# A change to a kernel

A Trainium2 kernel in Tile for eight cores. Each change is traced through the code before it is run; then its result is given, and at the end why.

## The inputs

From the reference program:

~~~python
kernel_name = 'mk_seq_preln_d1_jaxref_r8_94be7d'
_drawn_inputs = setup_float32
def setup_float32(seed: int=0):
    np.random.seed(seed)
    _w = jnp.asarray
    def _L0_attn_setup():
        import jax, jax.numpy as jnp
        import numpy as np
        D_MODEL = 128
        NUM_HEADS = 16
        DEPTH = D_MODEL // NUM_HEADS
        def _split_heads(t, B, S):
            return t.reshape(B, S, NUM_HEADS, DEPTH).transpose(0, 2, 1, 3)
        key = jax.random.key(0)
        ks = jax.random.split(key, 5)
        B, S = (2, 256)
        scale = 1.0 / np.sqrt(D_MODEL)
        return {'x': jax.random.normal(ks[0], (B, S, D_MODEL), dtype=jnp.float32), 'wq': jax.random.normal(ks[1], (D_MODEL, D_MODEL), dtype=jnp.float32) * scale, 'wk': jax.random.normal(ks[2], (D_MODEL, D_MODEL), dtype=jnp.float32) * scale, 'wv': jax.random.normal(ks[3], (D_MODEL, D_MODEL), dtype=jnp.float32) * scale, 'wo': jax.random.normal(ks[4], (D_MODEL, D_MODEL), dtype=jnp.float32) * scale, 'bo': jnp.zeros((D_MODEL,), dtype=jnp.float32)}
    _L0_attn_in = _L0_attn_setup()
    def _L0_ffn_setup():
        import jax, jax.numpy as jnp
        import numpy as np
        TOP_K = 2
        def _mlp(x, w_fc, w_proj):
            return jnp.square(jax.nn.relu(x @ w_fc.T)) @ w_proj.T
        key = jax.random.key(0)
        ks = jax.random.split(key, 6)
        B, S, D, E = (4, 256, 128, 8)
        d_ff = 4 * D
        x = jax.random.normal(ks[0], (B, S, D), dtype=jnp.float32)
        router_w = jax.random.normal(ks[1], (E, D), dtype=jnp.float32) * 0.02
        w_fc = jax.random.normal(ks[2], (E, d_ff, D), dtype=jnp.float32) * 0.02
        w_proj = jax.random.normal(ks[3], (E, D, d_ff), dtype=jnp.float32) * 0.02
        shared_fc = jax.random.normal(ks[4], (d_ff, D), dtype=jnp.float32) * 0.02
        shared_proj = jax.random.normal(ks[5], (D, d_ff), dtype=jnp.float32) * 0.02
        return {'x': x, 'router_w': router_w, 'w_fc': w_fc, 'w_proj': w_proj, 'shared_fc': shared_fc, 'shared_proj': shared_proj}
    _L0_ffn_in = _L0_ffn_setup()
    _d = {'L0_attn_x': _L0_attn_in['x'], 'L0_attn_wq': _L0_attn_in['wq'], 'L0_attn_wk': _L0_attn_in['wk'], 'L0_attn_wv': _L0_attn_in['wv'], 'L0_attn_wo': _L0_attn_in['wo'], 'L0_attn_bo': _L0_attn_in['bo'], 'L0_ffn_router_w': _L0_ffn_in['router_w'], 'L0_ffn_w_fc': _L0_ffn_in['w_fc'], 'L0_ffn_w_proj': _L0_ffn_in['w_proj'], 'L0_ffn_shared_fc': _L0_ffn_in['shared_fc'], 'L0_ffn_shared_proj': _L0_ffn_in['shared_proj']}
    _x0 = _d['L0_attn_x']
    _d['L0_attn_x'] = jax.random.normal(jax.random.fold_in(jax.random.key(0), 1), (32, 256, 128), dtype=_x0.dtype)
    del _x0
    return _d
def setup_float32(seed=0):
    import zlib
    import numpy as np
    out = dict(_drawn_inputs(seed))
    spreads = {'L0_attn_bo': (0.0, 0.1)}
    factors = {'L0_ffn_router_w': 3.234, 'L0_ffn_w_fc': 3.116, 'L0_ffn_w_proj': 2.854}
    for name, (base, spread) in spreads.items():
        noise = np.random.default_rng([zlib.crc32(name.encode()), seed]).standard_normal(out[name].shape)
        drawn = base * np.exp(spread * noise) if base else spread * noise
        out[name] = jnp.asarray(drawn.astype(out[name].dtype))
    for name, factor in factors.items():
        out[name] = (out[name] * factor).astype(out[name].dtype)
    return out
def setup_inputs():
    return {k: jnp.asarray(v).astype(jnp.bfloat16) for k, v in setup_float32(0).items()}
~~~

## The kernel

This version passes the check below.

~~~python
from concourse import bass, mybir
from concourse.libnrt import PhysicalAddress, get_dma_mask_from_physical, logical_to_physical_core_id
from concourse.masks import make_identity
BF = mybir.dt.bfloat16
F32 = mybir.dt.float32
ACTF = mybir.ActivationFunctionType
ALU = mybir.AluOpType
AX = mybir.AxisListType
NB = 4
D = 128
E = 8
SCALE = 1.0 / (8.0 ** 0.5)
MAX_SCHATTEN = (80.0 * 8.0 ** 0.5 / 128.0) ** 8
def input_shard_spec():
    cores = ("core_a", "core_b", "hbm")
    return {
        "L0_attn_x": (cores, None, None),
        "L0_ffn_w_fc": (cores, None, None),
        "L0_ffn_w_proj": (cores, None, None),
    }
def _rank0_sends(nc, tc, cc, dst, src, sem, out):
    for arm in tc.SwitchCoreId([mybir.EngineType.Pool, mybir.EngineType.SP], n=128):
        me = arm.logical % 8
        base = arm.logical - me
        root = _phys(base)
        if me:
            cc.remote_dma(dst[:, me], src, remote_sem=sem, pid=root.pnc, routing_id=root.rid,
                          dma_engine_mask=_mask(arm.logical, base))
        else:
            total = sum(bin(_mask(base + r, base)).count("1") for r in range(1, 8))
            nc.sync.dma_start(out=out[:, 0], in_=src)
            cc.wait_entry_barrier(synchronizes=[dst[:]])
            cc.wait_inc(sem, total, acquire=[dst[:]])
            nc.sync.dma_start(out=out[:, 1:8], in_=dst[:, 1:8])
class Step:
    def __init__(self, eng, dur=0.0, cols=0, alt=0.0, after=(), sig=None, alloc=(), free=(), lat=0.2, prio=None, rows=128):
        self.eng, self.dur, self.cols, self.alt, self.after, self.sig = eng, dur, cols, alt, after, sig
        self.alloc, self.free, self.lat, self.prio, self.rows = alloc, free, lat, prio, rows
class Task:
    def __init__(self, prio, n, gen):
        self.prio, self.n, self.gen, self.step, self.ready = prio, n, gen, next(gen), 0.0
def _list_schedule(tasks, engines, slots, signals, patience):
    live = [Task(prio, n, gen) for n, (prio, gen) in enumerate(tasks)]
    rings = {k: [0.0] * n for k, n in slots.items()}
    held = {}
    busy = {2: 4096}
    def clock(t):
        w = int(t / 3.4133)
        full = busy.get(w - 1, 0) >= 3060
        return 0.000833 if not full else 0.000513 if busy.get(w - 2, 0) >= 3060 else 0.000417
    while live:
        cands = []
        for task in live:
            st = task.step
            if any(a not in signals for a in st.after):
                continue
            t = max([task.ready] + [signals[a] + st.lat for a in st.after])
            if st.alloc:
                oldest = [rings[k][sum(o == k for o, _ in st.alloc[:m]) - slots[k] + len(rings[k])] for m, (k, _) in enumerate(st.alloc)]
                if None in oldest:
                    continue
                t = max([t] + oldest)
            mine = None
            for k, opt in enumerate(st.eng.split("|")):
                es = opt.split("+")
                start = max([t] + [engines[e] for e in es])
                dur = st.cols * clock(start) if st.cols else (st.alt if k else st.dur)
                if mine is None or start + dur + 0.3 < mine[3] + mine[4]:
                    mine = ((round(start, 1), task.prio if st.prio is None else st.prio, k, task.n), task, es, start, dur)
            cands.append(mine)
        if not cands:
            raise RuntimeError("no step can run: " + str([(t.step.eng, t.step.after, t.step.alloc) for t in live][:6]))
        best = min(cands, key=lambda c: c[0])
        while True:
            better = [c for c in cands if c[0][1] < best[0][1] and set(c[2]) & set(best[2])
                      and c[3] - best[3] < min(patience(c[0][1]), best[4] - 0.05)]
            if not better:
                break
            best = min(better, key=lambda c: c[0][1:])
        _, task, es, start, dur = best
        st, end = task.step, start + dur
        for e in es:
            engines[e] = end
        if st.cols and "PE" in es:
            w = int(start / 3.4133)
            here = min(1.0, ((w + 1) * 3.4133 - start) / (end - start))
            for win, part in ((w, here), (w + 1, 1.0 - here)):
                busy[win] = busy.get(win, 0) + st.cols * part * st.rows / 128
        for k, key in st.alloc:
            held[k, key] = len(rings[k])
            rings[k].append(None)
        for k, key in st.free:
            rings[k][held.pop((k, key))] = end + 0.2
        if st.sig:
            signals[st.sig] = end
        try:
            nxt = task.gen.send(es[0])
            same = set(nxt.eng.split("|")[0].split("+")) & set(es)
            task.step, task.ready = nxt, end + (0.1 if same else nxt.lat)
        except StopIteration:
            live.remove(task)
    return max(engines.values())
def _phys(logical):
    return PhysicalAddress.from_phys(logical_to_physical_core_id(logical))
def _mask(src, dst):
    return get_dma_mask_from_physical(logical_to_physical_core_id(src), logical_to_physical_core_id(dst))
def kernel(tc, ins, outs):
    nc = tc.nc
    x, out = ins["L0_attn_x"], outs[0]
    with (
        tc.sbuf_pool(name="const", bufs=1) as cp,
        tc.sbuf_pool(name="work", bufs=2) as wp,
        tc.sbuf_pool(name="hid", bufs=4) as hp,
        tc.psum_pool(name="big", bufs=5) as pb,
        tc.psum_pool(name="acc", bufs=1) as pa,
        tc.tile_pool(name="dram", bufs=2, space=bass.MemoryType.DRAM) as dp,
    ):
        nc.scalar.preload_act_table_set("natural_log_exp_and_others")
        x_sb = cp.tile([128, NB, 2, D], BF, name="x_sb")
        wts = {}
        for n in ("wq", "wk", "wv", "wo"):
            wts[n] = cp.tile([D, D], BF, name=n)
        bo_b = cp.tile([128, D], BF, name="bo_b")
        rw = cp.tile([E, D], BF, name="rw")
        fc_nat = cp.tile([128, 2, 4, D], BF, name="fc_nat")
        pj_nat = cp.tile([128, 2, 512], BF, name="pj_nat")
        def ldw(eng, n):
            eng.dma_start(out=wts[n][:], in_=ins["L0_attn_" + n][:, :])
        nc.sync.dma_start(out=x_sb[:, 0], in_=x[0].rearrange("(p t) d -> p t d", t=2))
        ldw(nc.scalar, "wk")
        ldw(nc.sync, "wq")
        ldw(nc.scalar, "wv")
        ident = cp.tile([128, 128], BF, name="ident")
        make_identity(nc, ident[:])
        for b in range(1, NB):
            nc.sync.dma_start(out=x_sb[:, b], in_=x[b].rearrange("(p t) d -> p t d", t=2))
        nc.scalar.dma_start(out=fc_nat[:, 0], in_=ins["L0_ffn_w_fc"][0].rearrange("(p c) d -> p c d", c=4))
        nc.scalar.dma_start(out=pj_nat[:, 0], in_=ins["L0_ffn_w_proj"][0])
        nc.sync.dma_start(out=bo_b[:], in_=ins["L0_attn_bo"][None, :].to_broadcast([128, D]))
        ldw(nc.sync, "wo")
        nc.sync.dma_start(out=rw[:], in_=ins["L0_ffn_router_w"][:, :])
        nc.sync.dma_start(out=fc_nat[:, 1], in_=ins["L0_ffn_shared_fc"].rearrange("(p c) d -> p c d", c=4))
        nc.sync.dma_start(out=pj_nat[:, 1], in_=ins["L0_ffn_shared_proj"][:, :])
        eps = cp.tile([128, 1], F32, name="eps")
        nc.gpsimd.memset(eps[:], 1e-5)
        wqp = cp.tile([128, 2, 2, 128], BF, name="wqp")
        wkp = cp.tile([128, 2, 128], BF, name="wkp")
        nc.gpsimd.memset(wqp[:], 0.0)
        nc.gpsimd.memset(wkp[:], 0.0)
        wq4 = wts["wq"][:].rearrange("p (T g j d) -> p T g j d", T=2, g=4, j=2)
        wk4 = wts["wk"][:].rearrange("p (T gj d) -> p T gj d", T=2, d=8)
        wqp4 = wqp[:].rearrange("p T j (g jj d) -> p T j g jj d", g=4, jj=2)
        kbi = cp.tile([128, 1], F32, name="kbi")
        def consts():
            for j in range(2):
                nc.vector.tensor_copy(out=wqp4[:, :, j, :, j, 0:8], in_=wq4[:, :, :, j, :])
            nc.vector.tensor_copy(out=wkp[:].rearrange("p T (gj d) -> p T gj d", d=16)[:, :, :, 0:8], in_=wk4)
            nc.vector.reduce_sum(out=kbi[:], in_=ident[:].rearrange("p (a c) -> p a c", c=16)[:, :, 8], axis=AX.X)
        shift = cp.tile([128, NB, 2, 2, 256], BF, name="shift")
        nc.vector.memset(shift[:, 1:NB], 0.0)
        km = cp.tile([128, 2, 4, (NB - 1) * 256], BF, name="km")
        for b in range(NB - 1):
            nc.gpsimd.memset(km[:, :, :, 256 * b:256 * b + 256], 0.0)
        vm = cp.tile([128, NB, 2, 16, 9], BF, name="vm")
        nc.gpsimd.memset(vm[:, :, :, :, 8:9], 1.0)
        xb = cp.tile([128, NB, 2, D], F32, name="xb")
        rwT = cp.tile([D, E], BF, name="rwT")
        xnT = cp.tile([128, NB, 2, 128], BF, name="xnT")
        kT = cp.tile([128, 2, NB * 256], BF, name="kT")
        qT = cp.tile([128, 2, 2, NB * 256], BF, name="qT")
        wmine = cp.tile([128, 2, 1024], BF, name="wmine")
        wall = cp.tile([128, 8, 1024], BF, name="wall")
        def fcT(e, c):
            return (wmine[:, 1] if e == E else wall[:, e])[:, c * 128:(c + 1) * 128]
        def pjT(e, c):
            return (wmine[:, 1] if e == E else wall[:, e])[:, 512 + c * 128:512 + (c + 1) * 128]
        every = [cp.tile([128, 8, 2 * D], BF, name=f"every{b}") for b in range(NB)]
        def layernorm(src, dst, nt, tag, apply=nc.vector):
            st = wp.tile([128, nt, 6], F32, tag=tag + "st", name="st")
            mv = wp.tile([128, nt, 2], F32, tag=tag + "mv", name="mv")
            for t in range(nt):
                nc.vector.bn_stats(out=st[:, t], in_=src[:, t])
                nc.vector.bn_aggr(out=mv[:, t], in_=st[:, t])
            rs = wp.tile([128, nt], F32, tag=tag + "rs", name="rs")
            nc.scalar.activation(out=rs[:], in_=mv[:, :, 1], func=ACTF.Ln, bias=eps[:])
            nc.scalar.activation(out=rs[:], in_=rs[:], func=ACTF.Exp, scale=-0.5)
            for t in range(nt):
                apply.tensor_scalar(out=dst[:, t], in0=src[:, t], scalar1=mv[:, t, 0:1], scalar2=rs[:, t:t + 1],
                                        op0=ALU.subtract, op1=ALU.mult)
        xns = {}
        def big_tile(name):
            return pb.tile([128, 512], F32, tag="big", name=name)
        def yp_tile(name):
            return pa.tile([128, 512], F32, tag="yp", name=name)
        def pro_ln(b):
            xns[b] = wp.tile([128, 2, D], BF, tag="xn", name="xn", bufs=4)
            layernorm(x_sb[:, b], xns[b], 2, "l1", nc.gpsimd if b > 1 else nc.vector)
        def pro_ln2(b):
            yield Step("DVE", 0.6)
            st = wp.tile([128, 2, 6], F32, tag="l1bst", name="st", bufs=3)
            mv = wp.tile([128, 2, 2], F32, tag="l1bmv", name="mv", bufs=3)
            for t in range(2):
                nc.vector.bn_stats(out=st[:, t], in_=x_sb[:, b, t])
            for t in range(2):
                nc.vector.bn_aggr(out=mv[:, t], in_=st[:, t])
            yield Step("ACT", 0.4, lat=0.4)
            rs = wp.tile([128, 2], F32, tag="l1brs", name="rs", bufs=3)
            nc.scalar.activation(out=rs[:], in_=mv[:, :, 1], func=ACTF.Ln, bias=eps[:])
            nc.scalar.activation(out=rs[:], in_=rs[:], func=ACTF.Exp, scale=-0.5)
            on = yield Step("Pool|DVE", 1.55, alt=0.46, sig=f"xn{b}")
            xns[b] = wp.tile([128, 2, D], BF, tag="xn", name="xn", bufs=4)
            for t in range(2):
                (nc.gpsimd if on == "Pool" else nc.vector).tensor_scalar(out=xns[b][:, t], in0=x_sb[:, b, t], scalar1=mv[:, t, 0:1], scalar2=rs[:, t:t + 1],
                                        op0=ALU.subtract, op1=ALU.mult)
        def pro_t(b0, n):
            yield Step("PE", cols=256 * n, alloc=[("yp", f"t{b0}")], after=[f"xn{b}" for b in range(b0, b0 + n)])
            pp = yp_tile("pp")
            tpv = pp[:].bitcast(BF)
            for b in range(b0, b0 + n):
                for t in range(2):
                    c = 2 * (b - b0) + t
                    nc.tensor.transpose(tpv[:, c * 128:(c + 1) * 128], xns[b][:, t], ident[:])
            yield Step("DVE", 0.2 * n, free=[("yp", f"t{b0}")], sig=f"xnT{b0 + n - 1}")
            nc.vector.tensor_copy(out=xnT[:, b0:b0 + n].rearrange("p b t n -> p (b t n)"), in_=tpv[:, 0:256 * n])
        def xT_of(b):
            return xnT[:, b].rearrange("p t n -> p (t n)")
        def pro_k(b, after):
            yield Step("PE", cols=512, alloc=[("big", f"k{b}")], after=[after])
            kp = big_tile("kp")[:].rearrange("p (T n) -> p T n", T=2)
            for T in range(2):
                nc.tensor.matmul(kp[:, T], lhsT=wkp[:, T], rhs=xT_of(b), start=True, stop=True)
            yield Step("DVE", 0.66, free=[("big", f"k{b}")], sig=f"k{b}")
            nc.vector.tensor_scalar(out=kT[:, :, 256 * b:256 * b + 256], in0=kp, scalar1=kbi[:], scalar2=None, op0=ALU.add)
        def pro_q(b, after):
            for T in range(2):
                yield Step("PE", cols=512, alloc=[("big", f"q{b}{T}")], after=[after], lat=0.0)
                qt = big_tile("qp")[:].rearrange("p (j n) -> p j n", j=2)
                for j in range(2):
                    nc.tensor.matmul(qt[:, j], lhsT=wqp[:, T, j], rhs=xT_of(b), start=True, stop=True)
                to = qT[:, T, :, 256 * b:256 * b + 256]
                if b == 0:
                    on = yield Step("ACT|DVE", 0.478, alt=0.6, free=[("big", f"q{b}{T}")], sig="q0" if T else "q0a")
                    (nc.scalar.copy if on == "ACT" else nc.vector.tensor_copy)(out=to, in_=qt)
                else:
                    yield Step("DVE", 0.6, free=[("big", f"q{b}{T}")], sig=f"q{b}" if T else f"q{b}a")
                    nc.vector.tensor_add(out=to, in0=qt, in1=shift[:, b, T])
        def pro_v(b, after):
            yield Step("PE", cols=256, alloc=[("yp", f"v{b}")], after=[after])
            vp = yp_tile("vp")
            for t in range(2):
                nc.tensor.matmul(vp[:, t * 128:(t + 1) * 128], lhsT=xnT[:, b, t], rhs=wts["wv"][:], start=True, stop=True)
            yield Step("DVE", 0.33, free=[("yp", f"v{b}")], sig=f"v{b}")
            nc.vector.tensor_copy(out=vm[:, b, :, :, 0:8], in_=vp[:, 0:256].rearrange("p (t h d) -> p t h d", t=2, d=8))
        def weights(e):
            pv = pj_nat[:, e].rearrange("p (f c) -> p c f", c=4)
            for half in range(2):
                yield Step("PE", cols=512, alloc=[("yp", f"w{e}{half}")], lat=0.0)
                tpv = yp_tile("tpw")[:].bitcast(BF)
                for c in range(4):
                    nc.tensor.transpose(tpv[:, c * 128:(c + 1) * 128], pv[:, c] if half else fc_nat[:, e, c], ident[:])
                yield Step("DVE", 0.33, free=[("yp", f"w{e}{half}")], sig=f"w{e}" if half else None)
                nc.vector.tensor_copy(out=wmine[:, e, half * 512:half * 512 + 512], in_=tpv[:, 0:512])
            if e == 0:
                yield Step("Pool", 0.5)
                inc = cc.remote_dma_broadcast_einops(wall[:], wmine[:, 0], remote_sem=cc.sems[NB], repeat="R p f -> S p R f")
                yield Step("Pool", 9.0, after=["xn3"], sig="wall")
                cc.wait_inc(cc.sems[NB], inc, acquire=[wall[:]])
        def router_w():
            yield Step("PE", cols=32, alloc=[("yp", "r")])
            rpv = yp_tile("rps")[:].bitcast(BF)
            nc.tensor.transpose(rpv[:, 0:E], rw[:], ident[0:E, 0:E])
            yield Step("DVE", 0.07, free=[("yp", "r")], sig="rwT")
            nc.vector.tensor_copy(out=rwT[:], in_=rpv[:, 0:E])
        P_tiles = {}
        done = []
        scs = {}
        def scores(b, i, g, sp=None):
            T, kt = i // 2, i % 2
            if sp is None:
                sp = scs[b, i, g] = big_tile("sp")
            spv = sp[:].rearrange("p (j q) -> p j q", j=2)
            qs = slice(b * 256, (b + 1) * 256)
            if b == 0:
                r = slice(32 * g, 32 * g + 32)
                nc.tensor.matmul(spv, lhsT=kT[r, T, kt * 128:kt * 128 + 128], rhs=qT[r, T, :, qs],
                                 start=True, stop=True, tile_position=(32 * g, 0))
            else:
                c = (b - 1) * 256 + kt * 128
                nc.tensor.matmul(spv, lhsT=km[:, T, g, c:c + 128], rhs=qT[:, T, :, qs], start=True, stop=True)
        def exps(b, i, g, sp=None):
            T, kt = i // 2, i % 2
            if sp is None:
                sp = scs.pop((b, i, g))
                done.append((b, i, g))
            if b not in P_tiles:
                P_tiles[b] = wp.tile([128, 2, 16, 256], BF, tag="P", name="P", bufs=3)
            h0 = 8 * T + 2 * g
            nc.scalar.activation(out=P_tiles[b][:, kt, h0:h0 + 2].rearrange("p h q -> p (h q)"), in_=sp[:], func=ACTF.Exp, scale=SCALE)
        x1s, ctxs, cTs, x2s, xn2s, sqs, ffn_in, hss = {}, {}, {}, {}, {}, {}, {}, {}
        chain = {}
        def attend(b, i, gp):
            keys = [("big", f"s{b}.{i}.{gp}.{gg}") for gg in range(2)]
            yield Step("PE", cols=1024 if b else 620, rows=128 if b else 32, prio=SCP[b], alloc=keys + [("sc", f"{b}.{i}.{gp}")], after=[f"km{b}" if b else "k0", f"q{b}" if i > 1 else f"q{b}a"] + ([f"ctx{b - 3}"] if b >= 3 else []))
            for gg in range(2):
                scores(b, i, 2 * gp + gg)
            for gg in range(2):
                yield Step("ACT", 0.478, free=keys[gg:gg + 1] + ([("sc", f"{b}.{i}.{gp}")] if gg else []), sig=f"P{b}.{i}.{gp}" if gg else None)
                exps(b, i, 2 * gp + gg)
        def block(b):
            after = [f"P{b}.{i}.{gp}" for i in range(4) for gp in range(2)] + ["safe_known", f"v{b}"]
            if b >= 2:
                after += [f"ch{b - 2}"]
            P = None
            for q in range(4):
                yield Step("PE", cols=880, rows=20, after=after, lat=0.1)
                if q == 0:
                    chain[b] = pa.tile([128, 512], F32, tag=f"m{b % 2}", name="chain")
                    nd = chain[b][:, 0:288].rearrange("p (t h d) -> p t h d", t=2, d=9)
                    P = P_tiles[b]
                for h in range(4 * q, 4 * q + 4):
                    for t in range(2):
                        for kt in range(2):
                            nc.tensor.matmul(nd[:, t, h], lhsT=P[:, kt, h, t * 128:(t + 1) * 128], rhs=vm[:, b, kt, h],
                                             start=(kt == 0), stop=(kt == 1))
            yield Step("DVE", 0.265, sig=f"pv{b}")
            rec = wp.tile([128, 2, 16, 1], F32, tag="rec", name="rec")
            nc.vector.reciprocal(out=rec[:], in_=nd[:, :, :, 8:9])
            yield Step("DVE", 0.335, sig=f"ctx{b}")
            ctx = wp.tile([128, 2, 16, 8], BF, tag="ctx", name="ctx")
            nc.vector.tensor_mul(out=ctx[:], in0=nd[:, :, :, 0:8], in1=rec[:].to_broadcast([128, 2, 16, 8]))
            yield Step("PE", cols=256)
            cpv = chain[b][:, 288:416].bitcast(BF)
            for t in range(2):
                nc.tensor.transpose(cpv[:, t * 128:(t + 1) * 128], ctx[:, t].rearrange("p h d -> p (h d)"), ident[:])
            yield Step("DVE", 0.2)
            cT = wp.tile([128, 256], BF, tag="cT", name="cT")
            nc.vector.tensor_copy(out=cT[:], in_=cpv[:, 0:256])
            yield Step("PE", cols=256)
            op = chain[b][:, 0:256]
            for t in range(2):
                nc.tensor.matmul(op[:, t * 128:(t + 1) * 128], lhsT=cT[:, t * 128:(t + 1) * 128], rhs=wts["wo"][:], start=True, stop=True)
            yield Step("DVE", 0.335, after=[f"xb{b}"])
            x1 = wp.tile([128, 2, D], F32, tag="x1", name="x1", bufs=4)
            nc.vector.tensor_add(out=x1[:], in0=op[:, 0:256].rearrange("p (t d) -> p t d", t=2), in1=xb[:, b])
            x1s[b] = x1
            yield Step("DVE", 0.6)
            st = wp.tile([128, 2, 6], F32, tag="l2st", name="st")
            mv = wp.tile([128, 2, 2], F32, tag="l2mv", name="mv")
            for t in range(2):
                nc.vector.bn_stats(out=st[:, t], in_=x1[:, t])
            for t in range(2):
                nc.vector.bn_aggr(out=mv[:, t], in_=st[:, t])
            yield Step("ACT", 0.43, lat=0.3)
            rs = wp.tile([128, 2], F32, tag="l2rs", name="rs")
            nc.scalar.activation(out=rs[:], in_=mv[:, :, 1], func=ACTF.Ln, bias=eps[:])
            nc.scalar.activation(out=rs[:], in_=rs[:], func=ACTF.Exp, scale=-0.5)
            yield Step("DVE", 0.512)
            xn = wp.tile([128, 2, D], BF, tag="xn2", name="xn2")
            for t in range(2):
                nc.vector.tensor_scalar(out=xn[:, t], in0=x1[:, t], scalar1=mv[:, t, 0:1], scalar2=rs[:, t:t + 1],
                                        op0=ALU.subtract, op1=ALU.mult)
            yield Step("PE", cols=256)
            tpv = chain[b][:, 288:416].bitcast(BF)
            for t in range(2):
                nc.tensor.transpose(tpv[:, t * 128:(t + 1) * 128], xn[:, t], ident[:])
            yield Step("DVE", 0.2, sig=f"x2T{b}")
            x2T = wp.tile([128, 2, 128], BF, tag="x2T", name="x2T", bufs=4)
            nc.vector.tensor_copy(out=x2T[:], in_=tpv[:, 0:256].rearrange("p (t n) -> p t n", t=2))
            x2s[b] = x2T
            yield Step("PE", 0.06, after=["rwT"])
            lg = chain[b][:, 416:432].rearrange("p (t e) -> p t e", t=2)
            for t in range(2):
                nc.tensor.matmul(lg[:, t], lhsT=x2T[:, t], rhs=rwT[:], start=True, stop=True)
            yield Step("DVE", 0.38, sig=f"lg{b}" if b else "ch0")
            m8 = wp.tile([128, 2, E], F32, tag="m8", name="m8")
            for t in range(2):
                nc.vector.max(out=m8[:, t], in_=lg[:, t])
            dl = wp.tile([128, 2, E], F32, tag="dl", name="dl")
            nc.vector.tensor_sub(out=dl[:], in0=lg, in1=m8[:, :, 0:1].to_broadcast([128, 2, E]))
            mk = wp.tile([128, 2, E], F32, tag="mk", name="mk")
            nc.vector.tensor_tensor(out=mk[:], in0=lg, in1=m8[:, :, 1:2].to_broadcast([128, 2, E]), op=ALU.is_ge)
            yield Step("ACT", 0.22)
            ex = wp.tile([128, 2, 2, E], F32, tag="ex", name="ex")
            nc.scalar.activation(out=ex[:, 0], in_=dl[:], func=ACTF.Exp)
            eh = wp.tile([128, 2, E], F32, tag="eh", name="eh")
            nc.scalar.activation(out=eh[:], in_=dl[:], func=ACTF.Exp, scale=0.5)
            yield Step("DVE", 0.55)
            nc.vector.tensor_mul(out=ex[:, 1], in0=mk[:], in1=ex[:, 0])
            mh = wp.tile([128, 2, E], F32, tag="mh", name="mh")
            nc.vector.tensor_mul(out=mh[:], in0=eh[:], in1=mk[:])
            zs = wp.tile([128, 2, 2], F32, tag="zs", name="zs")
            nc.vector.reduce_sum(out=zs[:], in_=ex[:], axis=AX.X)
            dn = wp.tile([128, 2], F32, tag="dn", name="dn")
            nc.vector.scalar_tensor_tensor(out=dn[:], in0=zs[:, 0], scalar=1e-9, in1=zs[:, 1], op0=ALU.mult, op1=ALU.max)
            yield Step("ACT", 0.34)
            nc.scalar.activation(out=dn[:], in_=dn[:], func=ACTF.Ln)
            nc.scalar.activation(out=dn[:], in_=dn[:], func=ACTF.Exp, scale=-0.5)
            yield Step("DVE", 0.09, sig=f"sq{b}")
            sq = wp.tile([128, 2, E], BF, tag="sq", name="sq", bufs=4)
            nc.vector.tensor_mul(out=sq[:], in0=mh[:], in1=dn[:].unsqueeze(2).to_broadcast([128, 2, E]))
            if b == 0:
                xsT = wp.tile([128, 2, E, 128], BF, tag="xsT", name="xsT", bufs=3)
                for t in range(2):
                    for half in range(2):
                        slot = [("big", f"b{t}{half}")]
                        yield Step("PE", cols=512, alloc=slot, lat=0.0)
                        bp = big_tile("bp")[:].rearrange("p (e n) -> p e n", e=4)
                        for e in range(4):
                            c = 4 * half + e
                            nc.tensor.matmul(bp[:, e], lhsT=sq[:, t, c:c + 1].to_broadcast([128, 128]), rhs=ident[:], start=True, stop=True)
                        yield Step("DVE", 0.6, free=slot, sig="xsT0" if t and half else None)
                        nc.vector.tensor_mul(out=xsT[:, t, 4 * half:4 * half + 4], in0=x2T[:, t:t + 1].to_broadcast([128, 4, 128]), in1=bp)
            else:
                yield Step("PE", 0.1)
                spv = chain[b][:, 432:496].bitcast(BF)
                nc.tensor.transpose(spv[0:16, 0:128], sq[:].rearrange("p t e -> p (t e)"), ident[:])
                yield Step("DVE", 0.13, sig=f"ch{b}")
                sqT = wp.tile([16, 128], BF, tag="sqT", name="sqT")
                nc.vector.tensor_copy(out=sqT[:], in_=spv[0:16, 0:128])
                yield Step("SP", 6.0)
                sqd = dp.tile([16, 128], BF, tag="sqd", name="sqd")
                nc.sync.dma_start(out=sqd[:], in_=sqT[:])
                bc = wp.tile([128, 2, E, 128], BF, tag="bc", name="bc")
                nc.sync.dma_start(out=bc[:].rearrange("p t e n -> p (t e n)"),
                                  in_=sqd[:].rearrange("r n -> (r n)").unsqueeze(0).to_broadcast([128, 2048]))
                yield Step("DVE", 1.21, sig=f"xsT{b}")
                xsT = wp.tile([128, 2, E, 128], BF, tag="xsT", name="xsT", bufs=3)
                for t in range(2):
                    nc.vector.tensor_mul(out=xsT[:, t], in0=x2T[:, t:t + 1].to_broadcast([128, E, 128]), in1=bc[:, t])
            ffn_in[b] = xsT
        order = [E] + list(range(E))
        yps = {}
        hrs = {}
        def expert(b, i, half):
            e = order[i]
            slot, hr = [("big", f"h{b}.{i}.{half}")], [("hr", f"{b}.{i}")]
            after = [f"H{b}.{i}"] if half else [f"x2T{b}", "shared"] if e == E else [f"xsT{b}", "wall"]
            yield Step("PE", cols=512, alloc=slot if half else slot + hr, after=after, sig=None if half else f"H{b}.{i}", lat=0.0)
            if not half:
                hrs[b, i] = hp.tile([128, 4, 256], BF, tag="hr", name="hr")
            hps = big_tile("hps")[:].rearrange("p (c n) -> p c n", c=2)
            for c in range(2):
                nc.tensor.matmul(hps[:, c], lhsT=fcT(e, 2 * half + c), rhs=(x2s[b][:] if e == E else ffn_in[b][:, :, e]),
                                 start=True, stop=True)
            on = yield Step("ACT|DVE", 0.478, alt=0.6, free=slot, sig=f"R{b}.{i}.{half}")
            to = hrs[b, i][:, 2 * half:2 * half + 2]
            if on == "DVE":
                nc.vector.tensor_scalar_max(out=to, in0=hps, scalar1=0.0)
            else:
                nc.scalar.activation(out=to, in_=hps, func=ACTF.Relu)
        def project(b, i):
            e = order[i]
            key = f"{b}.{i}"
            yield Step("DVE", 0.602, alloc=[("hs", key)], free=[("hr", key)], after=[f"R{b}.{i}.0", f"R{b}.{i}.1"])
            hr = hrs[b, i]
            hs = hp.tile([128, 4, 256], BF, tag="hs", name="hs")
            nc.vector.tensor_mul(out=hs[:], in0=hr[:], in1=hr[:])
            yield Step("PE", cols=1024, free=[("hs", key)], after=[f"Y{b}.{i - 1}" if i else f"out{b - 1}" if b else "pro_done"], sig=f"Y{b}.{i}")
            if i == 0:
                yps[b] = pa.tile([128, 2, D], F32, tag="yp", name="yp")
            for c in range(4):
                for t in range(2):
                    nc.tensor.matmul(yps[b][:, t], lhsT=hs[:, c, t * 128:(t + 1) * 128], rhs=pjT(e, c),
                                     start=(i == 0 and c == 0 and t == 0), stop=(i == E and c == 3),
                                     skip_group_check=True)
        yo = cp.tile([128, NB, 2, D], BF, name="yo")
        def finish(b):
            yield Step("DVE", 0.335, after=[f"Y{b}.{E}"], sig=f"out{b}")
            nc.vector.tensor_add(out=yo[:, b], in0=yps[b][:], in1=x1s[b][:])
            yield Step("Pool", 0.5, lat=1.0)
            ov = out[:, :, :].rearrange("(r b) (p t) d -> b p r (t d)", r=8, t=2)
            _rank0_sends(nc, tc, cc, every[b], yo[:, b].rearrange("p t d -> p (t d)"), cc.sems[b], ov[b])
        warm = cp.tile([128, 512], BF, name="warm")
        nc.vector.memset(warm[:], 0.0)
        wps = pa.tile([128, 512], F32, tag="m0", name="wps")
        for _ in range(10):
            nc.tensor.matmul(wps[:], lhsT=warm[:, 0:128], rhs=warm[:], start=True, stop=True)
        def guard_flag():
            blk = cp.tile([128, 128], BF, name="blk")
            onecol = cp.tile([128, 16], F32, name="onecol")
            yield Step("DVE", 0.25)
            nc.vector.reduce_sum(out=onecol[:], in_=ident[:].rearrange("p (h d) -> p h d", d=8), axis=AX.X)
            nc.vector.tensor_copy(out=blk[:].rearrange("p (h d) -> p h d", d=8), in_=onecol[:].unsqueeze(2).to_broadcast([128, 16, 8]))
            yield Step("PE", cols=256)
            gp = pa.tile([128, 512], F32, tag="m0", name="gp")
            nc.tensor.matmul(gp[:, 0:128], lhsT=wts["wq"][:], rhs=wts["wq"][:], start=True, stop=True)
            nc.tensor.matmul(gp[:, 128:256], lhsT=wts["wk"][:], rhs=wts["wk"][:], start=True, stop=True)
            yield Step("DVE", 0.34)
            g = cp.tile([128, 2, 128], BF, name="gram")
            nc.vector.tensor_mul(out=g[:], in0=gp[:, 0:256].rearrange("p (a n) -> p a n", a=2), in1=blk[:].unsqueeze(1).to_broadcast([128, 2, 128]))
            r = g
            for it in range(2):
                yield Step("PE", cols=256)
                rp = pa.tile([128, 512], F32, tag="m0", name="rp")
                for a in range(2):
                    nc.tensor.matmul(rp[:, a * 128:(a + 1) * 128], lhsT=r[:, a if it == 0 else 1 - a], rhs=r[:, 1 - a if it == 0 else a], start=True, stop=True)
                yield Step("DVE", 0.33)
                r = cp.tile([128, 2, 128], BF if it == 0 else F32, name=f"prod{it}")
                nc.vector.tensor_copy(out=r[:], in_=rp[:, 0:256].rearrange("p (a n) -> p a n", a=2))
            yield Step("DVE", 0.2)
            pr = cp.tile([128, 128], F32, name="prsq")
            nc.vector.tensor_mul(out=pr[:], in0=r[:, 0], in1=r[:, 1])
            yield Step("DVE", 0.35)
            rs = cp.tile([128, 1], F32, name="rowsum")
            nc.vector.reduce_sum(out=rs[:], in_=pr[:], axis=AX.X)
            yield Step("DVE", 0.15)
            cols = cp.tile([128, 16], F32, name="cols")
            nc.vector.tensor_scalar(out=cols[:], in0=onecol[:], scalar1=rs[:], scalar2=None, op0=ALU.mult)
            yield Step("PE", 0.15)
            hp_ = pa.tile([128, 512], F32, tag="m0", name="hsum")
            nc.tensor.matmul(hp_[0:1, 0:16], lhsT=one[:], rhs=cols[:], start=True, stop=True)
            yield Step("DVE", 0.1)
            mx = cp.tile([1, 1], F32, name="mx")
            nc.vector.reduce_max(out=mx[:], in_=hp_[0:1, 0:16], axis=AX.X)
            yield Step("DVE", 0.1, sig="safe")
            safe = cp.tile([1, 1], mybir.dt.int32, name="safe")
            nc.vector.tensor_scalar(out=safe[:], in0=mx[:], scalar1=MAX_SCHATTEN, scalar2=None, op0=ALU.is_lt)
            flags.append(safe)
        flags = []
        def true_max_shift(b, sc):
            xs = wp.tile([128, 256], BF, tag="xs", name="xs", bufs=1)
            qs = wp.tile([128, 2, 2, 256], BF, tag="qs", name="qs", bufs=1)
            ks = wp.tile([128, 2, 256], BF, tag="ks", name="ks", bufs=1)
            ms = wp.tile([128, 2, 2, 256], BF, tag="ms", name="ms", bufs=1)
            nc.vector.tensor_copy(out=xs[:].rearrange("p (a t n) -> p a t n", a=1, t=2), in_=xnT[:, bass.ds(b, 1)])
            for T in range(2):
                for j in range(2):
                    nc.tensor.matmul(sc[:, j * 256:j * 256 + 256], lhsT=wqp[:, T, j], rhs=xs[:], start=True, stop=True)
                nc.vector.tensor_copy(out=qs[:, T], in_=sc[:].rearrange("p (j n) -> p j n", j=2))
            for T in range(2):
                nc.tensor.matmul(sc[:, T * 256:T * 256 + 256], lhsT=wkp[:, T], rhs=xs[:], start=True, stop=True)
            nc.vector.tensor_scalar(out=ks[:], in0=sc[:].rearrange("p (T n) -> p T n", T=2), scalar1=kbi[:], scalar2=None, op0=ALU.add)
            for qt in range(2):
                qsl = slice(qt * 128, qt * 128 + 128)
                mt = wp.tile([128, 2, 2, 128], BF, tag="mt", name="mt")
                nc.vector.memset(mt[:], 0.0)
                for gr in range(4):
                    rows = slice(32 * gr, 32 * gr + 32)
                    for j in range(2):
                        for T in range(2):
                            nc.tensor.matmul(sc[:, T * 256:T * 256 + 256], lhsT=qs[rows, T, j, qsl], rhs=ks[rows, T],
                                             start=True, stop=True, tile_position=(32 * gr, 0))
                        mx = wp.tile([128, 2], F32, tag="rmx", name="rmx")
                        nc.vector.reduce_max(out=mx[:], in_=sc[:].rearrange("p (T n) -> p T n", T=2), axis=AX.X)
                        nc.vector.tensor_scalar(out=mt[:, :, j, 32 * gr + 16 * j + 8], in0=mx[:], scalar1=-1.0, scalar2=None, op0=ALU.mult)
                tpv = sc[:].bitcast(BF)[:, 0:512].rearrange("p (T j n) -> p T j n", T=2, j=2)
                for T in range(2):
                    for j in range(2):
                        nc.tensor.transpose(tpv[:, T, j], mt[:, T, j], ident[:])
                nc.vector.tensor_copy(out=ms[:, :, :, qsl], in_=tpv)
            nc.vector.tensor_add(out=qT[:, :, :, bass.ds(b * 256, 256)], in0=qs[:], in1=ms[:])
            nc.vector.tensor_copy(out=shift[:, bass.ds(b, 1)], in_=ms[:].unsqueeze(1))
        def load_flag():
            flags.append(nc.values_load(flags[0][0:1, 0:1], min_val=0, max_val=1))
        def guard():
            yield Step("PE+ACT+DVE", 1.2, after=["safe", "q0"] + [f"xnT{b}" for b in range(NB)], alloc=[("big", "g")], free=[("big", "g")], sig="guarded")
            flags.append(nc.values_load(flags[0][0:1, 0:1], min_val=0, max_val=1))
            sp = big_tile("spare")
            with tc.If(flags[1] < 1):
                with tc.For_i(0, NB, hint_engines=()) as b:
                    true_max_shift(b, sp)
                for u in done:
                    scores(*u, sp)
                    exps(*u, sp)
                for u, t in scs.items():
                    scores(*u, t)
        def send_weights():
            with tc.collective(replica_groups=[list(range(8))], shared_outs=[wall[:]], sems=1) as cw:
                inc = cw.remote_dma_broadcast_einops(wall[:], wmine[:, 0], remote_sem=cw.sems[0], repeat="R p f -> S p R f")
                cw.wait_inc(cw.sems[0], inc, acquire=[wall[:]])
        def early(b):
            for t in range(2):
                nc.gpsimd.tensor_add(out=xb[:, b, t], in0=x_sb[:, b, t], in1=bo_b[:])
        SCP = (4, 5.5, 5.5, None)
        PAT, V_AT, W1_AT, SC = (0.0, 0.0), 44.75, 14.70, 3
        A_AT, C_AT = ((12, 0.1), (47.19, 1.5), (22.41, 0.02), (18.10, 0.3)), ((38.83, 0.8), (59.31, 0.3), (67.99, 0.8), (80.56, 0.02))
        tasks = []
        def add(prio, gen):
            tasks.append((prio, gen))
        def mask_k(b):
            yield Step("SP", 2.2, after=[f"k{b}"], sig=f"km{b}")
            for g in range(4):
                nc.sync.dma_start(out=km[32 * g:32 * g + 32, :, g, (b - 1) * 256:b * 256], in_=kT[32 * g:32 * g + 32, :, b * 256:(b + 1) * 256])
        def startup():
            yield Step("DVE", 2.5, sig="xn0")
            pro_ln(0)
            consts()
            one_init()
        def join(names, sig):
            yield Step("SP", 0.0, after=names, sig=sig, lat=0.0)
        one = cp.tile([128, 1], F32, name="one")
        def one_init():
            nc.vector.memset(one[:], 1.0)
        def xbias(b):
            yield Step("Pool", 0.77, after=["xn3", f"xn{b}"], sig=f"xb{b}")
            early(b)
        add(0, startup())
        for b in range(NB):
            add(30 + b, xbias(b))
        add(1, pro_t(0, 1))
        add(2, pro_k(0, "xnT0"))
        add(3, pro_q(0, "xnT0"))
        add(14, weights(0))
        add(13, guard_flag())
        for b in range(1, NB):
            add(15 + b, pro_ln2(b))
            add(20 + 4 * (b - 1), pro_t(b, 1))
            add(21 + 4 * (b - 1), pro_k(b, f"xnT{b}"))
            add(22 + 4 * (b - 1), pro_q(b, f"xnT{b}"))
        add(31, pro_v(0, "xnT0"))
        add(32, router_w())
        for b in range(1, NB):
            add(20, mask_k(b))
            add(V_AT + b, pro_v(b, f"xnT{b}"))
        add(W1_AT, weights(1))
        add(0.5, guard())
        add(0, join(["guarded"], "safe_known"))
        add(0, join(["w1"], "shared"))
        add(0, join(["w0", "w1", "rwT"] + [f"v{b}" for b in range(NB)], "pro_done"))
        for b in range(NB):
            for i in range(4):
                for gp in range(2):
                    add(A_AT[b][0] + A_AT[b][1] * (2 * i + gp), attend(b, i, gp))
            add(5 + b, block(b))
            for i in range(9):
                for half in range(2):
                    add(C_AT[b][0] + C_AT[b][1] * i, expert(b, i, half))
                add(C_AT[b][0] + C_AT[b][1] * i, project(b, i))
            add(1, finish(b))
        engines = {"PE": 13.5, "ACT": 10.5, "DVE": 10.8, "Pool": 17.0, "SP": 0.0}
        slots = {"big": 5, "yp": 1, "hs": 4, "hr": 4, "sc": SC}
        with tc.collective(replica_groups=[list(range(8))], shared_outs=[wall[:]] + [every[b][:] for b in range(NB)], sems=NB + 1) as cc:
            with tc.manual_schedule(engines={mybir.EngineType.PE, mybir.EngineType.Activation, mybir.EngineType.DVE}):
                _list_schedule(tasks, engines, slots, {"out-1": 0.0}, lambda prio: PAT[0] if prio < 10 else PAT[1])
~~~

## The check

Each version is built for the chip and then run in the instruction-level simulator with its race detector on. The run must end, and the outputs must be finite and agree with the reference within bounds. A version can fail by a data race, a semaphore race, a deadlock, NaN or inf, wrong values, a read of memory that it has not written, or a refusal by the build. The simulator fills memory that was never written with NaN and refuses most reads of bytes that still belong to an earlier tile. Tile gives a tile its slot at its first write; tiles of one tag take their slots in the order in which the code first writes them, while other ready work may be reordered; a deadlock over slots is found when the kernel is built.

## Change 1, to the kernel above

~~~diff
--- before.py
+++ after.py
@@ -33,9 +33,9 @@
             cc.wait_inc(sem, total, acquire=[dst[:]])
             nc.sync.dma_start(out=out[:, 1:8], in_=dst[:, 1:8])
 class Step:
-    def __init__(self, eng, dur=0.0, cols=0, alt=0.0, after=(), sig=None, alloc=(), free=(), lat=0.2, prio=None, rows=128):
+    def __init__(self, eng, dur=0.0, cols=0, alt=0.0, after=(), sig=None, alloc=(), free=(), lat=0.2, prio=None, rows=128, margin=0.3):
         self.eng, self.dur, self.cols, self.alt, self.after, self.sig = eng, dur, cols, alt, after, sig
-        self.alloc, self.free, self.lat, self.prio, self.rows = alloc, free, lat, prio, rows
+        self.alloc, self.free, self.lat, self.prio, self.rows, self.margin = alloc, free, lat, prio, rows, margin
 class Task:
     def __init__(self, prio, n, gen):
         self.prio, self.n, self.gen, self.step, self.ready = prio, n, gen, next(gen), 0.0
@@ -63,9 +63,9 @@
             mine = None
             for k, opt in enumerate(st.eng.split("|")):
                 es = opt.split("+")
-                start = max([t] + [engines[e] for e in es])
+                start = max([t] + [engines.get(e, 0.0) for e in es])
                 dur = st.cols * clock(start) if st.cols else (st.alt if k else st.dur)
-                if mine is None or start + dur + 0.3 < mine[3] + mine[4]:
+                if mine is None or start + dur + st.margin < mine[3] + mine[4]:
                     mine = ((round(start, 1), task.prio if st.prio is None else st.prio, k, task.n), task, es, start, dur)
             cands.append(mine)
         if not cands:
@@ -80,7 +80,8 @@
         _, task, es, start, dur = best
         st, end = task.step, start + dur
         for e in es:
-            engines[e] = end
+            if e in engines:
+                engines[e] = end
         if st.cols and "PE" in es:
             w = int(start / 3.4133)
             here = min(1.0, ((w + 1) * 3.4133 - start) / (end - start))
@@ -110,7 +111,7 @@
     with (
         tc.sbuf_pool(name="const", bufs=1) as cp,
         tc.sbuf_pool(name="work", bufs=2) as wp,
-        tc.sbuf_pool(name="hid", bufs=4) as hp,
+        tc.sbuf_pool(name="hid", bufs=5) as hp,
         tc.psum_pool(name="big", bufs=5) as pb,
         tc.psum_pool(name="acc", bufs=1) as pa,
         tc.tile_pool(name="dram", bufs=2, space=bass.MemoryType.DRAM) as dp,
@@ -371,7 +372,7 @@
             lg = chain[b][:, 416:432].rearrange("p (t e) -> p t e", t=2)
             for t in range(2):
                 nc.tensor.matmul(lg[:, t], lhsT=x2T[:, t], rhs=rwT[:], start=True, stop=True)
-            yield Step("DVE", 0.38, sig=f"lg{b}" if b else "ch0")
+            yield Step("DVE", 0.38, sig=f"ch{b}" if BC[b] else None)
             m8 = wp.tile([128, 2, E], F32, tag="m8", name="m8")
             for t in range(2):
                 nc.vector.max(out=m8[:, t], in_=lg[:, t])
@@ -398,17 +399,17 @@
             yield Step("DVE", 0.09, sig=f"sq{b}")
             sq = wp.tile([128, 2, E], BF, tag="sq", name="sq", bufs=4)
             nc.vector.tensor_mul(out=sq[:], in0=mh[:], in1=dn[:].unsqueeze(2).to_broadcast([128, 2, E]))
-            if b == 0:
+            if BC[b]:
                 xsT = wp.tile([128, 2, E, 128], BF, tag="xsT", name="xsT", bufs=3)
                 for t in range(2):
                     for half in range(2):
-                        slot = [("big", f"b{t}{half}")]
+                        slot = [("big", f"b{b}.{t}{half}")]
                         yield Step("PE", cols=512, alloc=slot, lat=0.0)
                         bp = big_tile("bp")[:].rearrange("p (e n) -> p e n", e=4)
                         for e in range(4):
                             c = 4 * half + e
                             nc.tensor.matmul(bp[:, e], lhsT=sq[:, t, c:c + 1].to_broadcast([128, 128]), rhs=ident[:], start=True, stop=True)
-                        yield Step("DVE", 0.6, free=slot, sig="xsT0" if t and half else None)
+                        yield Step("DVE", 0.6, free=slot, sig=f"xsT{b}" if t and half else None)
                         nc.vector.tensor_mul(out=xsT[:, t, 4 * half:4 * half + 4], in0=x2T[:, t:t + 1].to_broadcast([128, 4, 128]), in1=bp)
             else:
                 yield Step("PE", 0.1)
@@ -417,7 +418,7 @@
                 yield Step("DVE", 0.13, sig=f"ch{b}")
                 sqT = wp.tile([16, 128], BF, tag="sqT", name="sqT")
                 nc.vector.tensor_copy(out=sqT[:], in_=spv[0:16, 0:128])
-                yield Step("SP", 6.0)
+                yield Step("DMA", 6.0)
                 sqd = dp.tile([16, 128], BF, tag="sqd", name="sqd")
                 nc.sync.dma_start(out=sqd[:], in_=sqT[:])
                 bc = wp.tile([128, 2, E, 128], BF, tag="bc", name="bc")
@@ -430,32 +431,32 @@
             ffn_in[b] = xsT
         order = [E] + list(range(E))
         yps = {}
-        hrs = {}
+        hss = {}
         def expert(b, i, half):
             e = order[i]
-            slot, hr = [("big", f"h{b}.{i}.{half}")], [("hr", f"{b}.{i}")]
+            slot, hs = [("big", f"h{b}.{i}.{half}")], [("hs", f"{b}.{i}")]
             after = [f"H{b}.{i}"] if half else [f"x2T{b}", "shared"] if e == E else [f"xsT{b}", "wall"]
-            yield Step("PE", cols=512, alloc=slot if half else slot + hr, after=after, sig=None if half else f"H{b}.{i}", lat=0.0)
+            yield Step("PE", cols=512, alloc=slot if half else slot + hs, after=after, sig=None if half else f"H{b}.{i}", lat=0.0)
             if not half:
-                hrs[b, i] = hp.tile([128, 4, 256], BF, tag="hr", name="hr")
+                hss[b, i] = hp.tile([128, 4, 256], BF, tag="hs", name="hs")
             hps = big_tile("hps")[:].rearrange("p (c n) -> p c n", c=2)
             for c in range(2):
                 nc.tensor.matmul(hps[:, c], lhsT=fcT(e, 2 * half + c), rhs=(x2s[b][:] if e == E else ffn_in[b][:, :, e]),
                                  start=True, stop=True)
-            on = yield Step("ACT|DVE", 0.478, alt=0.6, free=slot, sig=f"R{b}.{i}.{half}")
-            to = hrs[b, i][:, 2 * half:2 * half + 2]
+            on = yield Step("ACT|DVE", 0.478, alt=0.6, free=slot, margin=MG)
+            to = hss[b, i][:, 2 * half:2 * half + 2]
             if on == "DVE":
-                nc.vector.tensor_scalar_max(out=to, in0=hps, scalar1=0.0)
+                nc.vector.scalar_tensor_tensor(out=to, in0=hps, scalar=0.0, in1=hps, op0=ALU.max, op1=ALU.mult)
+                yield Step("DMA", sig=f"R{b}.{i}.{half}", lat=0.0)
             else:
                 nc.scalar.activation(out=to, in_=hps, func=ACTF.Relu)
+                yield Step("DVE", 0.335, sig=f"R{b}.{i}.{half}")
+                nc.vector.tensor_mul(out=to, in0=to, in1=to)
         def project(b, i):
             e = order[i]
-            key = f"{b}.{i}"
-            yield Step("DVE", 0.602, alloc=[("hs", key)], free=[("hr", key)], after=[f"R{b}.{i}.0", f"R{b}.{i}.1"])
-            hr = hrs[b, i]
-            hs = hp.tile([128, 4, 256], BF, tag="hs", name="hs")
-            nc.vector.tensor_mul(out=hs[:], in0=hr[:], in1=hr[:])
-            yield Step("PE", cols=1024, free=[("hs", key)], after=[f"Y{b}.{i - 1}" if i else f"out{b - 1}" if b else "pro_done"], sig=f"Y{b}.{i}")
+            yield Step("PE", cols=1024, free=[("hs", f"{b}.{i}")], sig=f"Y{b}.{i}",
+                       after=[f"R{b}.{i}.0", f"R{b}.{i}.1", f"Y{b}.{i - 1}" if i else f"out{b - 1}" if b else "pro_done"])
+            hs = hss.pop((b, i))
             if i == 0:
                 yps[b] = pa.tile([128, 2, D], F32, tag="yp", name="yp")
             for c in range(4):
@@ -571,14 +572,15 @@
         def early(b):
             for t in range(2):
                 nc.gpsimd.tensor_add(out=xb[:, b, t], in0=x_sb[:, b, t], in1=bo_b[:])
-        SCP = (4, 5.5, 5.5, None)
-        PAT, V_AT, W1_AT, SC = (0.0, 0.0), 44.75, 14.70, 3
-        A_AT, C_AT = ((12, 0.1), (47.19, 1.5), (22.41, 0.02), (18.10, 0.3)), ((38.83, 0.8), (59.31, 0.3), (67.99, 0.8), (80.56, 0.02))
+        SCP = (None, 4, 4, 30)
+        PAT, V_AT, W1_AT, SC = (0.0, 0), 25.48, 52.40, 3
+        BC, MG, YP = (1, 0, 0, 0), -0.2, -5
+        A_AT, C_AT = ((12, 0.1), (43.63, 2.5), (50.14, 0.3), (20.16, 1.5)), ((56.45, 0.3), (59.75, 0.3), (63.38, 0.02), (87.24, 0.02))
         tasks = []
         def add(prio, gen):
             tasks.append((prio, gen))
         def mask_k(b):
-            yield Step("SP", 2.2, after=[f"k{b}"], sig=f"km{b}")
+            yield Step("DMA", 2.2, after=[f"k{b}"], sig=f"km{b}")
             for g in range(4):
                 nc.sync.dma_start(out=km[32 * g:32 * g + 32, :, g, (b - 1) * 256:b * 256], in_=kT[32 * g:32 * g + 32, :, b * 256:(b + 1) * 256])
         def startup():
@@ -587,7 +589,7 @@
             consts()
             one_init()
         def join(names, sig):
-            yield Step("SP", 0.0, after=names, sig=sig, lat=0.0)
+            yield Step("DMA", 0.0, after=names, sig=sig, lat=0.0)
         one = cp.tile([128, 1], F32, name="one")
         def one_init():
             nc.vector.memset(one[:], 1.0)
@@ -625,10 +627,10 @@
             for i in range(9):
                 for half in range(2):
                     add(C_AT[b][0] + C_AT[b][1] * i, expert(b, i, half))
-                add(C_AT[b][0] + C_AT[b][1] * i, project(b, i))
+                add(C_AT[b][0] + C_AT[b][1] * i + YP, project(b, i))
             add(1, finish(b))
-        engines = {"PE": 13.5, "ACT": 10.5, "DVE": 10.8, "Pool": 17.0, "SP": 0.0}
-        slots = {"big": 5, "yp": 1, "hs": 4, "hr": 4, "sc": SC}
+        engines = {"PE": 13.5, "ACT": 10.5, "DVE": 10.8, "Pool": 17.0}
+        slots = {"big": 5, "yp": 1, "hs": 5, "sc": SC}
         with tc.collective(replica_groups=[list(range(8))], shared_outs=[wall[:]] + [every[b][:] for b in range(NB)], sems=NB + 1) as cc:
             with tc.manual_schedule(engines={mybir.EngineType.PE, mybir.EngineType.Activation, mybir.EngineType.DVE}):
                 _list_schedule(tasks, engines, slots, {"out-1": 0.0}, lambda prio: PAT[0] if prio < 10 else PAT[1])
~~~

### Trace

1. The diff, in order.
 - `Step` gains `margin`, default 0.3.
 - The engine lookup becomes `engines.get(e, 0.0)`, the choice uses `st.margin`, and `engines[e]` is updated only for known names.
 - Pool `hid` goes from 4 to 5 buffers.
 - In `block`, the logits step signals `ch{b}` only where `BC[b]`. The PE broadcast branch is taken for `BC[b]`, with slot keys `b{b}.{t}{half}` and signal `xsT{b}`.
 - Steps named "SP" become "DMA".
 - `expert` and `project` lose tag `hr`; tag `hs` now holds the squared activation. The DVE path becomes one `scalar_tensor_tensor`; the ACT path adds an in-place `tensor_mul`.
 - Priorities change, and `BC, MG, YP` are added.
 - `slots` becomes big 5, yp 1, hs 5, sc 3.

2. Scheduler names. "DMA" is absent from `engines`, so its start is `max([t, 0.0])`; the update is skipped by `if e in engines`. "SP" is requested nowhere after the change, so the missing key cannot raise. A zero-length DMA step gives `end = start`, and `signals[st.sig] = end`. Could the `while True` over `better` spin? Each pass takes a strictly lower `c[0][1]`, so it ends.

3. Names. `BC`, `MG` and `YP` are assigned in `kernel` before `tasks` and before any `add`. Generators first run at `next(gen)` in `Task`, later still. `hss = {}` rebinds the earlier `hss` in the same scope; `expert` and `project` read the later dict.

4. Block signals. With `BC = (1, 0, 0, 0)`, b=0 signals `ch0` at the logits and `xsT0` at t=1, half=1, as before. For b=1..3 the logits step has no signal, and `ch{b}` comes from the `sqT` copy. The old `lg{b}` appears in no printed `after` list. Block 2 waits `ch0` and block 3 waits `ch1`; both are produced.

5. The `hs` lifetime. At b=0, i=0, half 0 the PE step allocates `("hs","0.0")` and creates `hss[0,0]`; half 1 waits `H0.0`. Each half writes `to = hss[b, i][:, 2 * half:2 * half + 2]`, that is chunks 0..1 and 2..3. `project` waits `R0.0.0` and `R0.0.1`, then pops the entry, so both halves hold their reference by then. A middle trip, b=1 i=4, waits `Y1.3`; the last, b=3 i=8, signals `Y3.8`, which `finish(3)` awaits. All four chunks are written before the `c in range(4)` loop reads them.

6. Slots of `hs`. The ring permits the sixth allocation only when the entry five earlier is not `None`, so at most five tiles are live in issue order, matching `bufs=5`. Space: each tile is 4*256*2 = 2048 bytes per partition. The old tags held 4+4 tiles, 16 KiB; the new one holds 5, 10 KiB. Can later batches fill the ring while batch 0 waits? If 1.0 enters early, its slot returns only after `out0`. That would end in the RuntimeError of `_list_schedule`. Batch 0's priorities 56.45..58.85 precede batch 1's 59.75, but readiness times decide; this is not computable by hand in full. It remains possible, with no line making it certain.

7. The ACT path. `nc.scalar.activation(out=to, in_=hps, func=ACTF.Relu)` writes bf16 SBUF, then `tensor_mul(out=to, in0=to, in1=to)` squares it on DVE. The second step's `R` signal follows the multiply. Both are tile accesses, so Tile places the semaphores. Input and output are the same elements in the same order, and `tensor_tensor` has no 2-port mode by the Trainium skill's VectorE page. The result is relu squared in bf16, as before. The big slot is released after the ACT read, which is the last read of `hps` on that path.

8. The DVE path. The line is `scalar_tensor_tensor(out=to, in0=hps, scalar=0.0, in1=hps, op0=ALU.max, op1=ALU.mult)`. Arithmetically max(x,0)*x is relu squared. Is each operand legal? `hps` is `big_tile("hps")`, from `tc.psum_pool(name="big", bufs=5)`, 512 fp32, one 2 KiB bank. Thus both tensor inputs lie in PSUM. The Trainium skill's PSUM page states that a VectorE instruction may take at most one tensor input from PSUM, and that given two, trn2 reads the second as zeros without an error. The scalar 0.0 is an immediate and does not affect that limit; the named exceptions are pointer scalars and the inputs of the MATCH_VALUE_LOAD pairs, not this instruction's `in0` and `in1`.

9. Does an existing line already rely on two PSUM inputs? `tensor_sub(in0=lg, in1=m8...)`, `tensor_mul(in0=nd, in1=rec)`, `tensor_add(in0=qt, in1=shift)` and `tensor_add(in0=yps, in1=x1s)` each pair PSUM with SBUF. The removed `tensor_mul(out=hs, in0=hr, in1=hr)` read SBUF only. So the new instruction is the first of its kind here.

10. Is that path ever emitted? The ACT option is examined first. DVE replaces it when `start + dur + margin` is below ACT's end: with `MG = -0.2`, DVE start + 0.6 - 0.2 < ACT start + 0.478. If both are free, 0.400 < 0.478 holds, so DVE wins even on a tie. There are 4*9*2 = 72 such choices, and ACT also carries 64 score exponentials of 0.478, so DVE is picked often. If the second operand reads as zeros, those halves are max(x,0)*0 = 0, and their contribution to `yps` vanishes, giving finite wrong output. If the operand rule is checked at build, the kernel stops there.

11. Remaining places. `xsT` has three buffers, so batch 3's write waits for batch 0's expert reads, an order the signals do not enforce; the new priorities put batch 0's experts first, but the full list schedule cannot be worked by hand. `W1_AT` at 52.40 delays `w1`; `pro_done` and `shared` still await it. The `yp` ring of one is freed by every prologue user before `project(0, 0)` opens `yps[0]`. `mask_k` keeps its four copies and waits on `k{b}`. Collective sends and semaphores are unchanged.

12. Weighing. Names, signals, space and the `hs` lifetime close. Ring exhaustion and the `xsT` wait are possible only. The operand of step 8 breaks a stated hardware rule on a path that is taken whenever both engines are free. The printed lines do not show whether a build check catches it or zeros reach the output; a build check would be met first. The forecast is a refusal of the two-PSUM operand, with wrong values as the alternative should the builder let it through.

Verdict before the run: the build refuses it (chance of passing: 29 in 100).

### Result

The version was refused by the build.

~~~text
AssertionError: scalar_tensor_tensor: in0 and in1 cannot both be in PSUM; an instruction reads at most one non-scalar input from PSUM (copy one to SBUF first)
~~~

## Trying a fix

Step 8 found it. The message's in0 and in1 are both hps, a tile of the PSUM pool big, in the DVE arm of expert; one non-scalar PSUM input is the limit. The repair reads hps once into the hs tile, then squares it there, keeping tag hr gone.

~~~diff
--- before.py
+++ after.py
@@ -447,5 +447,6 @@
             to = hss[b, i][:, 2 * half:2 * half + 2]
             if on == "DVE":
-                nc.vector.scalar_tensor_tensor(out=to, in0=hps, scalar=0.0, in1=hps, op0=ALU.max, op1=ALU.mult)
+                nc.vector.tensor_scalar_max(out=to, in0=hps, scalar1=0.0)
+                nc.vector.tensor_mul(out=to, in0=to, in1=to)
                 yield Step("DMA", sig=f"R{b}.{i}.{half}", lat=0.0)
             else:
~~~

The first instruction has one PSUM input and the second reads only SBUF, in the form that the ACT arm already uses, so the operand rule is met. Values are relu rounded to bf16, then squared, as in the passing kernel. No tile, slot or signal is added and the list schedule stays as it was. What remains is a slot order over hs or xsT that the refusal may have hidden; that seems less likely than a pass. Chance of passing: 83 in 100.

The patched version passed the check.

The run confirms the patch: it cures the fault, adds no ordering beyond the data dependence, and passes with the change's priorities and five `hs` slots; it was not run on a chip. It gives up the fused DVE instruction, while the step still models 0.6 for the two that replace it. The slot orders that the forecast left open raised no fault in this version. The printed code shows no other instruction with two PSUM inputs.

## Why change 1 failed

The rule is the one in the Trainium skill's PSUM page: a VectorE instruction takes at most one tensor input from PSUM. Naming the same tile twice still makes two inputs.

The kernel before the change kept to it by writing relu to `hr` in SBUF first, with one PSUM input, and squaring from there in `project`.

On a chip. The build refuses this version, so no program exists and nothing reaches a chip.

The trace in hindsight. The forecast was right, and by the real cause. Step 8 decided it by placing both inputs in the `big` PSUM pool; step 10 showed when the branch is taken, its 0.400 against 0.478 holding on recount. The 72 choices (4\*9\*2), 64 exponentials (4\*4\*2\*2), 2048-byte tiles and 16 against 10 KiB also hold. Step 10 left open whether a build check or zeros would come; the result settles that as the check. Steps 6 and 11 left ring exhaustion and the `xsT` wait open, since the list schedule was not worked out. The patched version keeps the change's priorities, five `hs` slots and `bufs=3` for `xsT`, leaves the modelled steps alone, and passes, so neither stops it.

To carry over. When two elementwise steps are fused into one two-input VectorE instruction, check the memory of each tensor input: two tensor inputs in PSUM break the limit of one, whether they are two tiles or the same tile given as both `in0` and `in1`.
